# A change to a kernel

A Trainium2 kernel in raw Bass. Each change is traced through the code before it is run; then its result is given, and at the end why.

## The inputs

From the reference program:

~~~python
kernel_name = 'mk_adj_preln_d1_adj_r2_890202'
_drawn_inputs = setup_inputs
def setup_inputs(seed: int=0):
    np.random.seed(seed)
    _w = jnp.asarray
    def _rec_inputs():
        import jax
        import jax.numpy as jnp
        _gk = jax.random.key(seed)
        x = -0.0005207 + 1.001 * jax.random.normal(jax.random.fold_in(_gk, 1), (8192, 128), jnp.float32)
        _a = jax.random.bernoulli(jax.random.fold_in(_gk, 2), 0.000976562, (8192, 8192))
        _a = jnp.logical_or(_a, jnp.swapaxes(_a, -1, -2))
        _a = jnp.logical_or(_a, jnp.eye(8192, dtype=bool))
        _af = _a.astype(jnp.float32)
        _af = _af * jax.random.uniform(jax.random.fold_in(_gk, 3), (8192, 8192), jnp.float32, 0.05, 1)
        adj = _af
        return (x, adj)
    x, adj = _rec_inputs()
    def _L0_gnn_setup():
        import jax, jax.numpy as jnp
        import numpy as np
        N = 8192
        IN_DIM = 128
        OUT_DIM = 128
        def _message(X, A, W):
            deg = jnp.sum(A, axis=1, keepdims=True)
            A_norm = A / jnp.where(deg > 0, deg, 1.0)
            return A_norm @ X @ W
        key = jax.random.key(seed)
        k1, k2, k3, k4 = jax.random.split(key, 4)
        X = jax.random.normal(k1, (N, IN_DIM), dtype=jnp.float32)
        A = jax.random.uniform(k2, (N, N), dtype=jnp.float32)
        W_in = jax.random.normal(k3, (IN_DIM, OUT_DIM), dtype=jnp.float32) / np.sqrt(IN_DIM)
        W_out = jax.random.normal(k4, (IN_DIM, OUT_DIM), dtype=jnp.float32) / np.sqrt(IN_DIM)
        return {'X': X, 'A': A, 'W_in': W_in, 'W_out': W_out}
    _L0_gnn_all = _L0_gnn_setup()
    _L0_gnn_in = {k: v for k, v in _L0_gnn_all.items() if k in ('W_in', 'W_out')}
    del _L0_gnn_all
    return {'x': x, 'adj': adj, 'L0_gnn_W_in': _L0_gnn_in['W_in'], 'L0_gnn_W_out': _L0_gnn_in['W_out']}
def setup_inputs(seed=0):
    import zlib
    import numpy as np
    out = dict(_drawn_inputs(seed))
    spreads = {}
    factors = {}
    for name, (base, spread) in spreads.items():
        noise = np.random.default_rng([zlib.crc32(name.encode()), seed]).standard_normal(out[name].shape)
        drawn = base * np.exp(spread * noise) if base else spread * noise
        out[name] = jnp.asarray(drawn.astype(out[name].dtype))
    for name, factor in factors.items():
        out[name] = (out[name] * factor).astype(out[name].dtype)
    return out
~~~

## The kernel

This version passes the check below. Lines that stand in the diff are not repeated here, as marked.

~~~python
from contextlib import ExitStack
# ... lines 2 to 7 stand in the diff
    F32R = mybir.dt.float32r
    ALU = mybir.AluOpType
    ACT = mybir.ActivationFunctionType
    AX = mybir.AxisListType
    N, D = x.shape
    Q = 4
# ... lines 14 to 28 stand in the diff
            return ctx.enter_context(nc.sbuf_tensor(name, shape, dt))
        def pb(name):
# ... lines 31 to 37 stand in the diff
        w_in_sb = sb("w_in_sb", [P, D])
        w_out_sb = sb("w_out_sb", [P, D])
# ... lines 40 to 52 stand in the diff
        var_eps = sb("var_eps", [P, TILES])
        std = sb("std", [P, TILES])
        rstd = sb("rstd", [P, TILES])
        tmp = sb("tmp", [P, Q])
        tmp2 = sb("tmp2", [P, Q])
# ... lines 58 to 70 stand in the diff
        chunk_var = sem("chunk_var")
        chunk_std = sem("chunk_std")
        chunk_norm = sem("chunk_norm")
        chunk_hi = sem("chunk_hi")
# ... lines 75 to 82 stand in the diff
        col_used = sem("col_used")
        acc2_added = sem("acc2_added")
        out1_copied = sem("out1_copied")
        proj_ready = sem("proj_ready")
# ... lines 87 to 122 stand in the diff
            pool.wait_ge(ident_zeroed, 1)
# ... lines 124 to 268 stand in the diff
                dve.wait_ge(h_step, H_STEPS * c + 2 * Q)
                nc.vector.tensor_scalar(var_eps[:, tiles], mean_var[:, tiles, 1], LN_EPS, None,
                                        ALU.add).then_inc(chunk_var, 1)
            def chunk_normalise(c):
                tiles = slice(Q * c, Q * c + Q)
                dve.wait_ge(chunk_std, c + 1)
                steps = N_STEPS * c
                nc.vector.reciprocal(rstd[:, tiles], std[:, tiles]).then_inc(norm_step, 1)
                dve.wait_ge(norm_step, steps + 1)
                nc.vector.tensor_tensor(tmp[:, :], rstd[:, tiles], rstd[:, tiles], ALU.mult).then_inc(norm_step, 1)
                dve.wait_ge(norm_step, steps + 2)
                nc.vector.tensor_tensor(tmp2[:, :], tmp[:, :], var_eps[:, tiles], ALU.mult).then_inc(norm_step, 1)
                dve.wait_ge(norm_step, steps + 3)
                nc.vector.tensor_scalar(tmp[:, :], tmp2[:, :], -0.5, 1.5, ALU.mult, ALU.add).then_inc(norm_step, 1)
                dve.wait_ge(norm_step, steps + 4)
# ... lines 284 to 290 stand in the diff
                tiles = slice(Q * c, Q * c + Q)
                dve.wait_ge(chunk_hi, c + 1)
# ... lines 293 to 300 stand in the diff
                                        ALU.add).then_inc(acc2_added, 1)
            def guard(deg, step, count):
                nc.vector.tensor_scalar(tmp[:, :], deg, 0.0, None, ALU.max).then_inc(step, 1)
                dve.wait_ge(step, count + 1)
                nc.vector.scalar_tensor_tensor(tmp2[:, :], deg, 0.0, tmp[:, :], ALU.is_le, ALU.add).then_inc(step, 1)
                dve.wait_ge(step, count + 2)
                nc.vector.reciprocal(rdeg[:, :], tmp2[:, :]).then_inc(step, 1)
                dve.wait_ge(step, count + 3)
# ... lines 309 to 366 stand in the diff
            add_out2(LAST, BLOCKS - 1)
            finish_chunk(BLOCKS - 2, LAST + BLOCKS - 2)
            finish_rows(LAST, LAST + BLOCKS - 1)
            finish_chunk(BLOCKS - 1, LAST + BLOCKS)
def kernel(**inputs):
    import numpy as _np
    import concourse.bacc as _bacc
    from concourse import mybir as _mybir
    from concourse.bass_utils import run_bass_kernel_spmd as _run
    nc = _bacc.Bacc("TRN2", target_bir_lowering=False, num_devices=1)
    arrays, args = {}, []
    for name in ("x", "adj", "L0_gnn_W_in", "L0_gnn_W_out"):
        a = _np.ascontiguousarray(inputs[name])
        arrays[f"in_{name}"] = a
        args.append(nc.dram_tensor(f"in_{name}", a.shape, _mybir.dt.from_np(a.dtype), kind="ExternalInput").ap())
    shape = inputs["x"].shape
    args.append(nc.dram_tensor("out_0", shape, _mybir.dt.float32, kind="ExternalOutput").ap())
    gnn_layer_kernel(nc, *args)
    r = _run(nc, [arrays], core_ids=[0])
    return r.results[0]["out_0"]
~~~

## The check

Each version is built for the chip and then run in the instruction-level simulator with its race detector on. The run must end, and the outputs must be finite and agree with the reference within bounds. A version can fail by a data race, a semaphore race, a deadlock, NaN or inf, wrong values, a read of memory that it has not written, or a refusal by the build. The simulator fills memory that was never written with NaN and refuses most reads of bytes that still belong to an earlier tile. The race detector takes semaphore waits and drains, with what follows from them, as order. Queue order serves between TensorE's matmuls and transposes, except in the row-tile case below; on another engine it does not order a compute instruction's write after an earlier compute instruction's read, whatever the distance. It also counts as data races, when nothing orders them, two engines on one PSUM bank and 32-partition quadrant, reads included; two matmuls from different row tiles of one tiling mode into one bank and quadrant; and two Pool instructions in which different Q7 cores both read or both write the same 16 partitions, the cores being counted from each operand's start partition. A wait on an engine's compute instruction covers its earlier compute instructions. Most reads of SBUF or PSUM bytes last written under another tensor's name are refused, padding included.

## Change 1, to the kernel above

~~~diff
--- before.py
+++ after.py
@@ -2,6 +2,7 @@
 import concourse.bass as bass
 from concourse import mybir
 P = 128
+S = 32
 LN_EPS = 1e-5
 def gnn_layer_kernel(nc: bass.Bass, x: bass.AP, adj: bass.AP, w_in: bass.AP, w_out: bass.AP, out: bass.AP):
     F32 = mybir.dt.float32
@@ -14,15 +15,23 @@
     BW = Q * P
     PANELS = N // BW
     BLOCKS = N // BW
+    PAIRS = BLOCKS // 2
     TILES = N // P
-    UP = Q * BLOCKS
-    RAW = 4
+    UNITS = Q * BLOCKS
+    HALF = UNITS // 2
+    PAIR = 2 * Q
+    BUFS = 2
     RING = 4
     AHEAD = 2
-    assert D == P and PANELS == BLOCKS and BLOCKS % RAW == 0 and UP % RING == 0
-    x_tiles = x.rearrange("(t p) d -> p t d", p=P)
-    out_tiles = out.rearrange("(t p) d -> p t d", p=P)
-    adj_panels = adj.rearrange("(n q p) c -> n p q c", q=Q, p=P)
+    LAST = PANELS - 1
+    H_STEPS = 2 * Q
+    N_STEPS = 5
+    assert D == P and PANELS == BLOCKS and PAIRS % BUFS == 0 and UNITS % RING == 0
+    x_chunks = x.rearrange("(k p c) d -> k p (c d)", p=P, c=Q)
+    out_chunks = out.rearrange("(k p c) d -> k p (c d)", p=P, c=Q)
+    adj_panels = adj.rearrange("(n p c) j -> n p c j", p=P, c=Q)
+    adj_squares = adj.rearrange("(n i r) j -> n r i j", i=BW // S, r=S)
+    y_dram = nc.dram_tensor("y_rows", [PANELS, P, Q * D], F32, kind="Internal").ap()
     ctx = ExitStack()
     with ctx:
         def sb(name, shape, dt=F32):
@@ -31,7 +40,6 @@
             return ctx.enter_context(nc.psum_tensor(name, [P, BW], F32))
         def sem(name):
             return ctx.enter_context(nc.semaphore(name))
-        xy = sb("xy", [P, TILES, D])
         h_hi = sb("h_hi", [P, TILES, D], F32R)
         h_lo = sb("h_lo", [P, TILES, D], F32R)
         acc2 = sb("acc2", [P, N])
@@ -40,13 +48,18 @@
         ident = sb("ident", [P, P])
         colsum = sb("colsum", [P, TILES, PANELS])
         rowsum = sb("rowsum", [P, Q, BLOCKS])
-        raw = sb("raw", [P, RAW, Q, BW])
+        even = sb("even", [P, BUFS, Q, BW])
+        odd = sb("odd", [P, BUFS, Q, BW])
+        squares = sb("squares", [P, BUFS, BW // S, P])
+        col_t = sb("col_t", [P, 2, BW])
         row_hi = sb("row_hi", [P, RING, BW], F32R)
         row_lo = sb("row_lo", [P, RING, BW], F32R)
         col_hi = sb("col_hi", [P, RING, BW], F32R)
         col_lo = sb("col_lo", [P, RING, BW], F32R)
         hp_hi = sb("hp_hi", [P, Q, D], F32R)
         hp_lo = sb("hp_lo", [P, Q, D], F32R)
+        chunk = sb("chunk", [P, 2, Q, D])
+        rows = sb("rows", [P, Q, D])
         out1_sb = sb("out1_sb", [P, BW])
         stats = sb("stats", [P, Q, 6])
         mean_var = sb("mean_var", [P, TILES, 2])
@@ -58,13 +71,20 @@
         row_deg = sb("row_deg", [P, Q])
         col_deg = sb("col_deg", [P, Q])
         rdeg = sb("rdeg", [P, Q])
-        tr = [pb(f"tr{i}") for i in range(RING)]
+        norm = out1_sb[:, :].rearrange("p (q d) -> p q d", q=Q)
+        tr = [pb("tr0"), pb("tr1")]
         out2 = [pb("out2a"), pb("out2b")]
         out1 = pb("out1")
         proj = pb("proj")
-        x_loaded = [sem(f"x_loaded{c}") for c in range(BLOCKS)]
+        x_loaded = [sem("x_loaded0"), sem("x_loaded1")]
         w_loaded = sem("w_loaded")
-        raw_loaded = [sem(f"raw_loaded{r}") for r in range(RAW)]
+        even_loaded = [sem("even_loaded0"), sem("even_loaded1")]
+        odd_loaded = [sem("odd_loaded0"), sem("odd_loaded1")]
+        squares_loaded = [sem("squares_loaded0"), sem("squares_loaded1")]
+        rows_loaded = sem("rows_loaded")
+        y_stored = sem("y_stored")
+        y_loaded = [sem("y_loaded0"), sem("y_loaded1")]
+        out_stored = [sem("out_stored0"), sem("out_stored1")]
         ident_zeroed = sem("ident_zeroed")
         ident_ready = sem("ident_ready")
         acc2_zeroed = sem("acc2_zeroed")
@@ -75,8 +95,10 @@
         chunk_h = sem("chunk_h")
         hp_copied = sem("hp_copied")
         transposed = sem("transposed")
+        col_t_done = sem("col_t_done")
         row_hi_done = sem("row_hi_done")
-        row_lo_done = sem("row_lo_done")
+        row_lo_dve = sem("row_lo_dve")
+        row_lo_pool = sem("row_lo_pool")
         col_hi_done = sem("col_hi_done")
         col_lo_done = sem("col_lo_done")
         row_used = sem("row_used")
@@ -87,36 +109,50 @@
         proj_used = sem("proj_used")
         rowsum_read = sem("rowsum_read")
         h_step, norm_step, row_step, col_step = sem("h_step"), sem("norm_step"), sem("row_step"), sem("col_step")
-        out_stored = sem("out_stored")
-        norm = out1_sb[:, :].rearrange("p (q d) -> p q d", q=Q)
         block = ctx.enter_context(nc.Block())
         def wait(eng, semaphore, value):
             if not isinstance(value, int) or value > 0:
                 eng.wait_ge(semaphore, value)
-        LAST = PANELS - 1
-        H_STEPS = 2 * Q
-        N_STEPS = 5
+        def first_panel(p):
+            return isinstance(p, int) and p == 0
+        def on_pool(p, k):
+            return first_panel(p) or k % 2 == 1
+        def row_lo_count(p, k):
+            if first_panel(p):
+                return 0, k + 1
+            return HALF * p + (k + 2) // 2, HALF * (p + 1) + (k + 1) // 2
+        def loads_of_slot(p, m):
+            return PAIRS // BUFS * p + m // BUFS + 1
+        def row_tile(k):
+            source = even if k % PAIR < Q else odd
+            return source[:, k // PAIR % BUFS, k % Q, :]
+        def col_tile(k):
+            return 2 * (k // PAIR) + k % 2, k % PAIR // 2
+        def tile_columns(cols, c):
+            return cols.rearrange("p (i c) -> p c i", c=Q)[:, c]
         @block.sync
         def _(sp):
-            def load_x(c):
-                sp.dma_start(xy[:, Q * c:Q * c + Q, :], x_tiles[:, Q * c:Q * c + Q, :]).then_inc(x_loaded[c], 16)
-            def load_blocks(p):
-                for b in range(BLOCKS):
-                    wait(sp, transposed, UP * p + Q * (b - RAW + 1))
-                    wait(sp, row_lo_done, UP * p + Q * (b - RAW + 1))
-                    if isinstance(p, int) and p == 0 and b + 2 < BLOCKS:
-                        load_x(b + 2)
-                    src = adj_panels[p] if isinstance(p, int) else adj_panels[bass.ds(p, 1)].rearrange("a p q c -> (a p) q c")
-                    sp.dma_start(raw[:, b % RAW], src[:, :, BW * b:BW * b + BW]).then_inc(raw_loaded[b % RAW], 16)
-            load_x(0)
-            load_x(1)
-            load_blocks(0)
+            def load_pairs(p):
+                for m in range(PAIRS):
+                    slot = m % BUFS
+                    before = PAIR * (m - BUFS)
+                    col = 2 * m * BW
+                    for semaphore, count in zip((row_lo_dve, row_lo_pool), row_lo_count(p, before + Q - 1)):
+                        wait(sp, semaphore, count)
+                    wait(sp, transposed, HALF * p + Q * (m - BUFS + 1))
+                    sp.dma_start(even[:, slot], adj_panels[p][:, :, col:col + BW]).then_inc(even_loaded[slot], 16)
+                    wait(sp, col_t_done, HALF * p + Q * (m - BUFS + 1))
+                    for a in range(Q):
+                        quad = col + BW + P * a
+                        sp.dma_start(squares[S * a:S * a + S, slot], adj_squares[p][:, :, quad:quad + P]
+                                     ).then_inc(squares_loaded[slot], 16)
+                    for semaphore, count in zip((row_lo_dve, row_lo_pool), row_lo_count(p, before + PAIR - 1)):
+                        wait(sp, semaphore, count)
+                    sp.dma_start(odd[:, slot], adj_panels[p][:, :, col + BW:col + 2 * BW]
+                                 ).then_inc(odd_loaded[slot], 16)
+            load_pairs(0)
             with sp.Fori(1, PANELS) as p:
-                load_blocks(p)
-            for c in range(BLOCKS):
-                sp.wait_ge(proj_used, LAST + c + 1 if c < BLOCKS - 1 else PANELS + BLOCKS)
-                sp.dma_start(out_tiles[:, Q * c:Q * c + Q, :], xy[:, Q * c:Q * c + Q, :]).then_inc(out_stored, 16)
-            sp.wait_ge(out_stored, 16 * BLOCKS)
+                load_pairs(p)
         @block.gpsimd
         def _(pool):
             nc.gpsimd.memset(ident[:, :], 0.0).then_inc(ident_zeroed, 1)
@@ -124,145 +160,202 @@
             nc.gpsimd.affine_select(out=ident[:, :], in_=ident[:, :], compare_op=ALU.not_equal, fill=1.0, base=0,
                                     pattern=[[-1, P]], channel_multiplier=1).then_inc(ident_ready, 1)
             nc.gpsimd.memset(acc2[:, :], 0.0).then_inc(acc2_zeroed, 1)
-            def copy_panel_h(p):
-                for q in range(Q):
-                    wait(pool, row_used, UP * (p - 1) + UP - Q + q + 1)
-                    pool.wait_ge(chunk_h, p + 1)
-                    nc.gpsimd.tensor_copy(hp_hi[:, q:q + 1, :], h_hi[:, bass.ds(Q * p + q, 1), :]).then_inc(hp_copied, 1)
-                    nc.gpsimd.tensor_copy(hp_lo[:, q:q + 1, :], h_lo[:, bass.ds(Q * p + q, 1), :]).then_inc(hp_copied, 1)
-            copy_panel_h(0)
+            def split_units(p):
+                for k in range(UNITS):
+                    if on_pool(p, k):
+                        pool.wait_ge(row_hi_done, UNITS * p + k + 1)
+                        nc.gpsimd.tensor_tensor(row_lo[:, k % RING, :], row_tile(k),
+                                                row_hi[:, k % RING, :].bitcast(F32), ALU.subtract
+                                                ).then_inc(row_lo_pool, 1)
+            split_units(0)
             with pool.Fori(1, PANELS) as p:
-                copy_panel_h(p)
+                split_units(p)
         @block.tensor
         def _(pe):
-            def transpose(q, b, t):
-                return nc.tensor.transpose(tr[q % RING][:, P * t:P * t + P], raw[:, b % RAW, t, P * q:P * q + P],
+            def transpose(k, t):
+                source = even[:, k // PAIR % BUFS, t, :]
+                return nc.tensor.transpose(tr[k // 2 % 2][:, P * t:P * t + P], tile_columns(source, col_tile(k)[1]),
                                            ident[:, :])
-            def wait_transpose(p, b, q):
-                wait(pe, col_lo_done, UP * p + Q * b + q - RING + 1)
-                if q == 0:
-                    pe.wait_ge(raw_loaded[b % RAW], 16 * (BLOCKS // RAW * p + b // RAW + 1))
-            def project(rhs, lhs):
-                for q in range(Q):
-                    last = nc.tensor.matmul(proj[:, P * q:P * q + P], lhs[:, P * q:P * q + P], rhs[:, :],
-                                            start=True, stop=True)
-                last.then_inc(proj_ready, 1)
+            def wait_transpose(p, k):
+                wait(pe, col_lo_done, UNITS * p + k - 3)
+                if k % PAIR == 0:
+                    pe.wait_ge(even_loaded[k // PAIR % BUFS], 16 * loads_of_slot(p, k // PAIR))
             def project_panel(p, used):
                 pe.wait_ge(out1_copied, p + 1)
                 wait(pe, proj_used, used)
-                project(w_in_sb, out1_sb)
+                for q in range(Q):
+                    last = nc.tensor.matmul(proj[:, P * q:P * q + P], out1_sb[:, P * q:P * q + P], w_in_sb[:, :],
+                                            start=True, stop=True)
+                last.then_inc(proj_ready, 1)
             def project_chunk(c, used):
                 pe.wait_ge(acc2_added, BLOCKS * LAST + c + 1)
                 pe.wait_ge(proj_used, used)
-                project(w_out_sb, acc2[:, BW * c:BW * c + BW])
-            def multiply_blocks(p, first=False, last=False):
-                for b in range(BLOCKS):
-                    if not first and b == 1:
+                for q in range(Q):
+                    last = nc.tensor.matmul(proj[:, P * q:P * q + P], tile_columns(acc2[:, BW * c:BW * c + BW], q),
+                                            w_out_sb[:, :], start=True, stop=True)
+                last.then_inc(proj_ready, 1)
+            def multiply_units(p, last=False):
+                first = first_panel(p)
+                for k in range(UNITS):
+                    unit = UNITS * p + k
+                    b, q, slot = k // Q, k % Q, k % RING
+                    if k == Q and not first:
                         project_panel(p - 1, p - 1)
-                    if last and b >= 2:
-                        project_chunk(b - 2, PANELS - 1 + b - 2)
-                    for q in range(Q):
-                        unit = UP * p + Q * b + q
-                        ahead = Q * b + q + AHEAD
-                        transposes = not last or ahead < UP
-                        if transposes:
-                            ap, ab, aq = (p, ahead // Q, ahead % Q) if ahead < UP else (p + 1, 0, ahead - UP)
-                            wait_transpose(ap, ab, aq)
-                            transpose(aq, ab, 0)
-                        pe.wait_ge(row_lo_done, unit + 1)
-                        if b == 0:
-                            pe.wait_ge(hp_copied, 2 * (Q * p + q + 1))
-                        if q == 0:
-                            wait(pe, acc2_added, BLOCKS * p + b - 1)
-                        slot = q % RING
-                        o2 = out2[b % 2][:, :]
-                        nc.tensor.matmul(o2, hp_hi[:, q, :], row_hi[:, slot, :], start=q == 0, stop=False)
-                        if transposes:
-                            transpose(aq, ab, 1)
-                        nc.tensor.matmul(o2, hp_hi[:, q, :], row_lo[:, slot, :], start=False, stop=False)
-                        if transposes:
-                            transpose(aq, ab, 2)
-                        nc.tensor.matmul(o2, hp_lo[:, q, :], row_hi[:, slot, :], start=False,
-                                         stop=q == Q - 1).then_inc(row_used, 1)
-                        if transposes:
-                            transpose(aq, ab, 3).then_inc(transposed, 1)
-                        pe.wait_ge(col_lo_done, unit + 1)
-                        if b == 0 and q == 0:
-                            wait(pe, out1_copied, p)
-                        if first and q == 0:
-                            pe.wait_ge(chunk_h, b + 1)
-                        t = Q * b + q
-                        o1 = out1[:, :]
-                        nc.tensor.matmul(o1, h_hi[:, t, :], col_hi[:, slot, :], start=t == 0, stop=False)
-                        nc.tensor.matmul(o1, h_hi[:, t, :], col_lo[:, slot, :], start=False, stop=False)
-                        nc.tensor.matmul(o1, h_lo[:, t, :], col_hi[:, slot, :], start=False,
-                                         stop=t == TILES - 1).then_inc(col_used, 1)
+                    if q == 0 and last and b >= 2:
+                        project_chunk(b - 2, LAST + b - 2)
+                    ahead = k + AHEAD
+                    transposes = k % 2 == 0 and not (last and ahead >= UNITS)
+                    if transposes:
+                        wait_transpose(*((p, ahead) if ahead < UNITS else (p + 1, ahead - UNITS)))
+                        transpose(ahead % UNITS, 0)
+                    if on_pool(p, k):
+                        pe.wait_ge(row_lo_pool, row_lo_count(p, k)[1])
+                    else:
+                        pe.wait_ge(row_lo_dve, row_lo_count(p, k)[0])
+                    if b == 0:
+                        pe.wait_ge(hp_copied, 2 * (Q * p + q + 1))
+                    if q == 0:
+                        wait(pe, acc2_added, BLOCKS * p + b - 1)
+                    o2 = out2[b % 2][:, :]
+                    nc.tensor.matmul(o2, hp_hi[:, q, :], row_hi[:, slot, :], start=q == 0, stop=False)
+                    if transposes:
+                        transpose(ahead % UNITS, 1)
+                    nc.tensor.matmul(o2, hp_hi[:, q, :], row_lo[:, slot, :], start=False, stop=False)
+                    if transposes:
+                        transpose(ahead % UNITS, 2)
+                    nc.tensor.matmul(o2, hp_lo[:, q, :], row_hi[:, slot, :], start=False,
+                                     stop=q == Q - 1).then_inc(row_used, 1)
+                    if transposes:
+                        transpose(ahead % UNITS, 3).then_inc(transposed, 1)
+                    pe.wait_ge(col_lo_done, unit + 1)
+                    if k == 0:
+                        wait(pe, out1_copied, p)
+                    c, tile = col_tile(k)
+                    t = Q * c + tile
+                    if first:
+                        pe.wait_ge(chunk_h, c + 1)
+                    o1 = out1[:, :]
+                    nc.tensor.matmul(o1, h_hi[:, t, :], col_hi[:, slot, :], start=k == 0, stop=False)
+                    nc.tensor.matmul(o1, h_hi[:, t, :], col_lo[:, slot, :], start=False, stop=False)
+                    nc.tensor.matmul(o1, h_lo[:, t, :], col_hi[:, slot, :], start=False,
+                                     stop=k == UNITS - 1).then_inc(col_used, 1)
             pe.wait_ge(ident_ready, 1)
             pe.wait_ge(w_loaded, 32)
-            for q in range(AHEAD):
-                wait_transpose(0, 0, q)
-                for t in range(Q - 1):
-                    transpose(q, 0, t)
-                transpose(q, 0, Q - 1).then_inc(transposed, 1)
-            multiply_blocks(0, first=True)
+            wait_transpose(0, 0)
+            for t in range(Q - 1):
+                transpose(0, t)
+            transpose(0, Q - 1).then_inc(transposed, 1)
+            multiply_units(0)
             with pe.Fori(1, LAST) as p:
-                multiply_blocks(p)
-            multiply_blocks(LAST, last=True)
-            project_chunk(BLOCKS - 2, PANELS - 1 + BLOCKS - 2)
-            project_panel(LAST, PANELS - 1 + BLOCKS - 1)
-            project_chunk(BLOCKS - 1, PANELS + BLOCKS - 1)
+                multiply_units(p)
+            multiply_units(LAST, last=True)
+            project_chunk(BLOCKS - 2, LAST + BLOCKS - 2)
+            project_panel(LAST, LAST + BLOCKS - 1)
+            project_chunk(BLOCKS - 1, LAST + BLOCKS)
         @block.scalar
         def _(act):
-            act.dma_start(w_in_sb[:, :], w_in).then_inc(w_loaded, 16)
-            act.dma_start(w_out_sb[:, :], w_out).then_inc(w_loaded, 16)
+            def flat(tiles):
+                return tiles.rearrange("p q d -> p (q d)")
+            def load_x(c):
+                wait(act, chunk_norm, c - 1)
+                act.dma_start(flat(chunk[:, c % 2]), x_chunks[c]).then_inc(x_loaded[c % 2], 16)
+            def load_rows(p):
+                wait(act, y_stored, 16 * p)
+                act.dma_start(flat(rows[:, :, :]), x_chunks[p]).then_inc(rows_loaded, 16)
+            def store_y(p):
+                act.wait_ge(proj_used, p + 1)
+                act.dma_start(y_dram[p], flat(rows[:, :, :])).then_inc(y_stored, 16)
+            def load_y(c):
+                wait(act, out_stored[c % 2], 16 * (c // 2))
+                act.dma_start(flat(chunk[:, c % 2]), y_dram[c]).then_inc(y_loaded[c % 2], 16)
+            def store_out(c):
+                act.wait_ge(proj_used, LAST + c + 1 if c < BLOCKS - 1 else PANELS + BLOCKS)
+                done = chunk[:, c % 2] if c < BLOCKS - 1 else rows[:, :, :]
+                act.dma_start(out_chunks[c], flat(done)).then_inc(out_stored[c % 2], 16)
             def chunk_sqrt(c):
+                tiles = slice(Q * c, Q * c + Q)
                 act.wait_ge(chunk_var, c + 1)
-                tiles = slice(Q * c, Q * c + Q)
                 nc.scalar.activation(std[:, tiles], var_eps[:, tiles], ACT.Sqrt).then_inc(chunk_std, 1)
             def chunk_relu(c):
                 act.wait_ge(chunk_norm, c + 1)
                 nc.scalar.activation(h_hi[:, Q * c:Q * c + Q, :], norm, ACT.Relu).then_inc(chunk_hi, 1)
-            def split_units(p, first=False):
-                for b in range(BLOCKS):
-                    for q in range(Q):
-                        unit = UP * p + Q * b + q
-                        slot = q % RING
-                        if q == 0:
-                            act.wait_ge(raw_loaded[b % RAW], 16 * (BLOCKS // RAW * p + b // RAW + 1))
-                        if b == 0 and q == 0:
-                            wait(act, rowsum_read, p)
-                        wait(act, row_used, unit - RING + 1)
-                        nc.scalar.activation(row_hi[:, slot, :], raw[:, b % RAW, q, :], ACT.Copy,
-                                             accum_out=rowsum[:, q, b:b + 1]).then_inc(row_hi_done, 1)
-                        act.wait_ge(transposed, unit + 1)
-                        wait(act, col_used, unit - RING + 1)
-                        t = Q * b + q
-                        nc.scalar.activation(col_hi[:, slot, :], tr[slot][:, :], ACT.Copy,
-                                             accum_out=colsum[:, t, bass.ds(p, 1)]).then_inc(col_hi_done, 1)
-                        if first and q == 1 and b + 2 < BLOCKS:
-                            chunk_sqrt(b + 2)
-                        if first and q == 2 and b + 1 < BLOCKS:
-                            chunk_relu(b + 1)
-                        if not first and b == 0 and q == 1:
-                            copy_out1(p - 1)
             def copy_out1(p):
-                act.wait_ge(col_used, UP * p + UP)
+                act.wait_ge(col_used, UNITS * p + UNITS)
                 wait(act, proj_ready, p)
                 nc.scalar.activation(out1_sb[:, :], out1[:, :], ACT.Copy).then_inc(out1_copied, 1)
-            chunk_sqrt(0)
-            chunk_relu(0)
-            chunk_sqrt(1)
-            split_units(0, first=True)
-            with act.Fori(1, PANELS) as p:
+            def split_units(p, last=False):
+                first = first_panel(p)
+                for k in range(UNITS):
+                    unit = UNITS * p + k
+                    b, q, slot, m = k // Q, k % Q, k % RING, k // PAIR
+                    if q == 0:
+                        loaded = (even_loaded, odd_loaded)[b % 2][m % BUFS]
+                        act.wait_ge(loaded, 16 * loads_of_slot(p, m))
+                    if k == 0:
+                        wait(act, rowsum_read, p)
+                    wait(act, row_used, unit - RING + 1)
+                    nc.scalar.activation(row_hi[:, slot, :], row_tile(k), ACT.Copy,
+                                         accum_out=rowsum[:, q, b:b + 1]).then_inc(row_hi_done, 1)
+                    if k % 2 == 0:
+                        act.wait_ge(transposed, HALF * p + k // 2 + 1)
+                        source = tr[k // 2 % 2][:, :]
+                    else:
+                        act.wait_ge(col_t_done, HALF * p + k // 2 + 1)
+                        source = col_t[:, k // 2 % 2, :]
+                    wait(act, col_used, unit - RING + 1)
+                    c, tile = col_tile(k)
+                    nc.scalar.activation(col_hi[:, slot, :], source, ACT.Copy,
+                                         accum_out=colsum[:, Q * c + tile, bass.ds(p, 1)]).then_inc(col_hi_done, 1)
+                    if first:
+                        if q == 0 and b + 2 < BLOCKS:
+                            if b + 4 < BLOCKS:
+                                load_x(b + 4)
+                        if q == 2 and b + 2 < BLOCKS:
+                            chunk_relu(b + 2)
+                        if q == 3 and b + 3 < BLOCKS:
+                            chunk_sqrt(b + 3)
+                    else:
+                        if k == 1:
+                            copy_out1(p - 1)
+                        if b == 3 and q == 0:
+                            store_y(p - 1)
+                        if b == 5 and q == 0:
+                            load_rows(p)
+                    if last:
+                        if b == 0 and q == 2:
+                            load_y(0)
+                            load_y(1)
+                        if b >= 3 and q == 1:
+                            store_out(b - 3)
+                        if b >= 3 and q == 3:
+                            load_y(b - 1)
+            load_x(0)
+            load_x(1)
+            act.dma_start(w_in_sb[:, :], w_in).then_inc(w_loaded, 16)
+            act.dma_start(w_out_sb[:, :], w_out).then_inc(w_loaded, 16)
+            load_rows(0)
+            for c in range(2):
+                chunk_sqrt(c)
+                chunk_relu(c)
+                load_x(c + 2)
+            chunk_sqrt(2)
+            split_units(0)
+            with act.Fori(1, LAST) as p:
                 split_units(p)
+            split_units(LAST, last=True)
             copy_out1(LAST)
+            for c in range(BLOCKS - 3, BLOCKS):
+                store_out(c)
+            act.wait_ge(out_stored[0], 16 * BLOCKS // 2)
+            act.wait_ge(out_stored[1], 16 * BLOCKS // 2)
+            act.wait_ge(y_stored, 16 * LAST)
         @block.vector
         def _(dve):
             def chunk_stats(c):
                 tiles = slice(Q * c, Q * c + Q)
-                dve.wait_ge(x_loaded[c], 16)
-                for q in range(Q):
-                    nc.vector.bn_stats(stats[:, q, :], xy[:, Q * c + q, :]).then_inc(h_step, 1)
+                dve.wait_ge(x_loaded[c % 2], 16 * (c // 2 + 1))
+                for q in range(Q):
+                    nc.vector.bn_stats(stats[:, q, :], chunk[:, c % 2, q, :]).then_inc(h_step, 1)
                 dve.wait_ge(h_step, H_STEPS * c + Q)
                 for q in range(Q):
                     nc.vector.bn_aggr(mean_var[:, Q * c + q, :], stats[:, q, :]).then_inc(h_step, 1)
@@ -284,7 +377,7 @@
                 nc.vector.tensor_tensor(tmp2[:, :], rstd[:, tiles], tmp[:, :], ALU.mult).then_inc(norm_step, 1)
                 dve.wait_ge(norm_step, steps + 5)
                 for q in range(Q):
-                    last = nc.vector.tensor_scalar(norm[:, q, :], xy[:, Q * c + q, :], mean_var[:, Q * c + q, 0:1],
+                    last = nc.vector.tensor_scalar(norm[:, q, :], chunk[:, c % 2, q, :], mean_var[:, Q * c + q, 0:1],
                                                    tmp2[:, q:q + 1], ALU.subtract, ALU.mult)
                 last.then_inc(chunk_norm, 1)
             def chunk_low(c):
@@ -293,8 +386,8 @@
                 nc.vector.scalar_tensor_tensor(h_lo[:, tiles, :], norm, 0.0, h_hi[:, tiles, :].bitcast(F32),
                                                ALU.max, ALU.subtract).then_inc(chunk_h, 1)
             def add_out2(p, b):
-                dve.wait_ge(row_used, UP * p + Q * b + Q)
-                if b == 0 and isinstance(p, int) and p == 0:
+                dve.wait_ge(row_used, UNITS * p + Q * b + Q)
+                if b == 0 and first_panel(p):
                     dve.wait_ge(acc2_zeroed, 1)
                 cols = slice(BW * b, BW * b + BW)
                 nc.vector.tensor_tensor(acc2[:, cols], out2[b % 2][:, :], acc2[:, cols],
@@ -309,58 +402,83 @@
             def sum_rows():
                 nc.vector.tensor_reduce(row_deg[:, :], rowsum[:, :, :], AX.X, ALU.add).then_inc(rowsum_read, 1)
             def finish_rows(p, uses):
+                dve.wait_ge(rows_loaded, 16 * (p + 1))
                 dve.wait_ge(rowsum_read, p + 1)
                 guard(row_deg[:, :], row_step, 3 * p)
                 dve.wait_ge(proj_ready, uses + 1)
                 for q in range(Q):
-                    tile = xy[:, bass.ds(Q * p + q, 1), :]
-                    part = proj[:, P * q:P * q + P].rearrange("p (a d) -> p a d", a=1)
-                    last = nc.vector.scalar_tensor_tensor(tile, part, rdeg[:, q:q + 1], tile, ALU.mult, ALU.add)
+                    last = nc.vector.scalar_tensor_tensor(rows[:, q, :], proj[:, P * q:P * q + P], rdeg[:, q:q + 1],
+                                                          rows[:, q, :], ALU.mult, ALU.add)
                 last.then_inc(proj_used, 1)
             def finish_chunk(c, uses):
-                dve.wait_ge(col_hi_done, UP * LAST + Q * c + Q)
+                dve.wait_ge(col_hi_done, UNITS * LAST + PAIR * (c // 2 + 1))
                 nc.vector.tensor_reduce(col_deg[:, :], colsum[:, Q * c:Q * c + Q, :], AX.X, ALU.add).then_inc(col_step, 1)
                 dve.wait_ge(col_step, 4 * c + 1)
                 guard(col_deg[:, :], col_step, 4 * c + 1)
                 dve.wait_ge(proj_ready, uses + 1)
-                dve.wait_ge(proj_used, uses)
-                for q in range(Q):
-                    tile = xy[:, Q * c + q, :]
+                if c < BLOCKS - 1:
+                    dve.wait_ge(y_loaded[c % 2], 16 * (c // 2 + 1))
+                else:
+                    dve.wait_ge(proj_used, uses)
+                for q in range(Q):
+                    tile = chunk[:, c % 2, q, :] if c < BLOCKS - 1 else rows[:, q, :]
                     last = nc.vector.scalar_tensor_tensor(tile, proj[:, P * q:P * q + P], rdeg[:, q:q + 1], tile,
                                                           ALU.mult, ALU.add)
                 last.then_inc(proj_used, 1)
-            def split_units(p, first=False, last=False):
-                for b in range(BLOCKS):
-                    for q in range(Q):
-                        unit = UP * p + Q * b + q
-                        slot = q % RING
+            def copy_h(p, q):
+                wait(dve, row_used, UNITS * p - Q + q + 1)
+                dve.wait_ge(chunk_h, p + 1)
+                nc.vector.tensor_copy(hp_hi[:, q:q + 1, :], h_hi[:, bass.ds(Q * p + q, 1), :]).then_inc(hp_copied, 1)
+                nc.vector.tensor_copy(hp_lo[:, q:q + 1, :], h_lo[:, bass.ds(Q * p + q, 1), :]).then_inc(hp_copied, 1)
+            def transpose_odd(p, k):
+                slot = k // PAIR % BUFS
+                if k % PAIR == 1:
+                    dve.wait_ge(squares_loaded[slot], 16 * Q * loads_of_slot(p, k // PAIR))
+                tile = squares[:, slot].rearrange("p i (s c) -> p c i s", c=Q)[:, col_tile(k)[1]]
+                nc.vector.transpose(col_t[:, k // 2 % 2, :].rearrange("p (t m) -> p m t", t=Q),
+                                    tile).then_inc(col_t_done, 1)
+            def split_units(p, last=False):
+                first = first_panel(p)
+                for k in range(UNITS):
+                    unit = UNITS * p + k
+                    b, q, slot = k // Q, k % Q, k % RING
+                    if k % 2 == 0:
+                        wait(dve, col_hi_done, unit - 2)
+                        wait(dve, col_lo_done, unit - 2)
+                        transpose_odd(p, k + 1)
+                    if b == 0:
+                        copy_h(p, q)
+                    if not on_pool(p, k):
                         dve.wait_ge(row_hi_done, unit + 1)
-                        nc.vector.tensor_tensor(row_lo[:, slot, :], raw[:, b % RAW, q, :],
-                                                row_hi[:, slot, :].bitcast(F32), ALU.subtract).then_inc(row_lo_done, 1)
-                        dve.wait_ge(col_hi_done, unit + 1)
-                        nc.vector.tensor_tensor(col_lo[:, slot, :], tr[slot][:, :],
-                                                col_hi[:, slot, :].bitcast(F32), ALU.subtract).then_inc(col_lo_done, 1)
-                        if q == 1 and b > 0:
-                            add_out2(p, b - 1)
-                        if q == 1 and b == 0 and not first:
-                            add_out2(p - 1, BLOCKS - 1)
-                        if first:
-                            if q == 0 and b + 2 < BLOCKS:
-                                chunk_stats(b + 2)
-                            if q == 1 and b + 1 < BLOCKS:
-                                chunk_normalise(b + 1)
-                            if q == 3 and b + 1 < BLOCKS:
-                                chunk_low(b + 1)
-                        elif b == 1 and q == 3:
-                            finish_rows(p - 1, p - 1)
-                        if last and b >= 2 and q == 3:
-                            finish_chunk(b - 2, LAST + b - 2)
+                        nc.vector.tensor_tensor(row_lo[:, slot, :], row_tile(k), row_hi[:, slot, :].bitcast(F32),
+                                                ALU.subtract).then_inc(row_lo_dve, 1)
+                    dve.wait_ge(col_hi_done, unit + 1)
+                    source = tr[k // 2 % 2][:, :] if k % 2 == 0 else col_t[:, k // 2 % 2, :]
+                    nc.vector.tensor_tensor(col_lo[:, slot, :], source, col_hi[:, slot, :].bitcast(F32),
+                                            ALU.subtract).then_inc(col_lo_done, 1)
+                    if q == 1 and b > 0:
+                        add_out2(p, b - 1)
+                    if k == 1 and not first:
+                        add_out2(p - 1, BLOCKS - 1)
+                    if first:
+                        if q == 1 and b + 2 < BLOCKS:
+                            chunk_normalise(b + 2)
+                        if q == 2 and b + 3 < BLOCKS:
+                            chunk_stats(b + 3)
+                        if q == 3 and b + 2 < BLOCKS:
+                            chunk_low(b + 2)
+                    elif b == 1 and q == 3:
+                        finish_rows(p - 1, p - 1)
+                    if last and b >= 2 and q == 3:
+                        finish_chunk(b - 2, LAST + b - 2)
                 sum_rows()
-            chunk_stats(0)
-            chunk_normalise(0)
-            chunk_low(0)
-            chunk_stats(1)
-            split_units(0, first=True)
+            dve.sem_inc(row_lo_dve, HALF)
+            for c in range(2):
+                chunk_stats(c)
+                chunk_normalise(c)
+                chunk_low(c)
+            chunk_stats(2)
+            split_units(0)
             with dve.Fori(1, LAST) as p:
                 split_units(p)
             split_units(LAST, last=True)
~~~

### Trace

1. Hunks in order.
- Constants: `S`, `PAIRS`, `UNITS`=64, `HALF`=32, `PAIR`=8, `BUFS`=2. With N=8192: BW=512, PANELS=BLOCKS=16, PAIRS=8, TILES=64.
- Row layout becomes `(k p c)`: partition p holds four consecutive rows. `adj_squares` views and DRAM `y_dram` are new.
- Buffers: `xy` and `raw` go; `even`, `odd`, `squares`, `col_t`, `chunk`, `rows` come. PSUM `tr` shrinks to 2.
- Semaphores: per-slot load semaphores, `col_t_done`, `row_lo_dve`, `row_lo_pool`, `y_stored`, `y_loaded`, `out_stored` pair.
- SP loads pairs; Pool takes the odd `row_lo` units, and in panel 0 all of them; PE transposes even units; ACT issues the x, y and output DMAs; DVE transposes odd units and copies `hp`.

2. Space per partition. Removed: xy 32 KiB, raw 32 KiB. Added: even 16, odd 16, squares 2*16*128*4=16, col_t 4, chunk 4, rows 2 = 58 KiB. SBUF shrinks. PSUM is 2+2+1+1=6 banks.

3. Is the column mapping consistent? Row tile q of panel p holds rows 512p+4i+q, and h tile Q*c+q holds the same rows since x is loaded with `(k p c)`. Column block c, tile t means columns 512c+4i+t. `tile_columns(source, t)` rearranges "p (i c) -> p c i" and picks t: 128 columns of step 4. The PE output is [128 columns, 128 rows of row tile t], at `P*t`. Thus col_hi's free position is row tile t, partition i. out1 [D, 512] is projected as `out1_sb[:, P*q:...]` for q; rows[:, q] matches 512p+4i+q.

4. out2's free axis is natural columns 0..511 of block b; `acc2` is natural, and `project_chunk` uses step-4 columns q. chunk[:, q] matches.

5. Unit order: k%8<4 is block 2m from even, else block 2m+1 from odd, so b=k//Q agrees. `col_tile`: even k gives c=2m, tile (k%8)//2; odd k gives c=2m+1. Every (c, tile) occurs once. `transpose` always uses `even`, correct for even k.

6. DVE transpose layout. `squares[S*a:S*a+S, slot]` has shape [32, 16, 128], fed from `adj_squares[p]` = [r=32, i=16, j], columns col+512+128a. So squares partition 32a+r, i, j' holds A[512p+32i+r, 512(2m+1)+128a+j']. The view "p i (s c) -> p c i s" at c=t gives [P, 16, 32] with element j'=4s+t. A 32x32 block transpose per i yields out partition 32a+s, block i, position r = A[512p+32i+r, 512c+128a+4s+t]. Column index 4(32a+s)+t: partition 32a+s, correct. Output must put row 32i+r at free position (row%4)*128+row//4. With r=4μ+τ, row=4(8i+μ)+τ, giving position τ*128+8i+μ. The output view "p (t m) -> p m t" walks m=0..127, t=0..3, linear index 4m+t = row = 32i+r. So linear order matches when the output is streamed in order. Input shape is [P,16,32], output [P,128,4].

7. Are those shapes legal? Each has 512 elements; the innermost output run is 4, input 32. Whether the builder's `transpose` demands equal shapes, or 32-wide blocks over a flattened free axis, is not stated; the Trainium skill says that 32x32 blocks transpose independently and that both dims are to be divisible by 32. fp32 output into SBUF is used. This remains a question.

8. SP slot reuse. m=0, p=0: before=-16; `row_lo_count(0,-13)` returns (0,-12), skipped. m=2: before=0, even slot: (0,4): Pool finished k=0..3. transposed >= 4*(1)=4: even units 0,2,4,6, all transposes from that pair. ACT's reads of even precede `row_lo` by `row_hi_done`. Squares wait: col_t_done>=4. Odd: row_lo count k=7 gives pool 8. Fine.
For p=1, m=0: before=-16, count k=-13: (32+(-11)//2, 64+(-12)//2) = (32-6, 64-6) = (26,58). DVE starts with `sem_inc(row_lo_dve, HALF)`=32, so 26 passes; pool 58: panel 0 ended at 64 and unit k=48+3=51 is the 52nd. Needed 52; 58 over-waits. Is it deadlocking? Pool reaches 58 at unit 57 of panel 0, all of whose loads (pair 7) precede p=1 in SP order. No block. For p=2, m=0: dve 32*2-6=58, from base 32 plus panel 1's 26: even units 0..50, which covers k=50. pool 32*3-6=90=64+26: odd units to 51. Exact. transposed 32p-4: pairs up to 5 of the prior panel, 4 per pair: 24+32(p-1)=32p-8 needed; Q*(0-2+1)=-4 means pair 6's? For m=2, 4 is units through pair 0; for m=0, -4 is through pair 6 of 8, which is 28 = seven pairs, pairs 0..6, and slot 0 holds pair 6. Correct. Rechecking row_lo: pair 6 covers k=48..55, and k=51 is its even half: consistent.

9. Does SP deadlock on even before odd? even pair 2 waits for pair 0's transposes and row_lo; squares for col_t; odd for k<8. Units only need pairs 0 and 1 then. Lookahead transpose of unit 16 (pair 2) sits at k=14, and Pool/DVE finish k<8 without it. Clear.

10. Semaphore increments on a load slot: four `squares` DMAs share one semaphore, and DVE waits for 64*count. The next load of the slot comes only after col_t_done through that pair, itself after the wait; sums are full. `even_loaded` alike: SP waits on row_lo, which follows ACT's wait; PE's wait on the same is covered by `transposed`.

11. x loads. ACT: load_x(0), load_x(1) (waits chunk_norm c-1=0: none). Loop c=0: sqrt, relu, load_x(2) waiting chunk_norm>=1: buffer 0's last read is norm. Good. load_x(c) waits c-1, meaning chunks 0..c-2 are normalised. In `split_units`, b=0: load_x(4) needs chunk_norm 3; chunk_normalise(2) is DVE at b=0,q=1, needing chunk_std 3 (chunk_sqrt(2) done before). 12. Does chunk_norm reach 3 in time? The prologue on DVE runs chunk_normalise for c=0 and c=1 only (`for c in range(2):`), then `chunk_stats(2)`; chunk_norm is 2. The only later increment to 3 comes from `if q == 1 and b + 2 < BLOCKS: chunk_normalise(b + 2)` at k=1. At k=1 DVE first runs `dve.wait_ge(col_hi_done, unit + 1)`, that is col_hi_done >= 2, ahead of the normalise. ACT supplies col_hi_done: at k=0 it issues col_hi (count 1), then, since q==0 and b=0, calls `load_x(4)`, whose `wait(act, chunk_norm, c - 1)` asks for 3. The k=1 activations follow in the same ACT stream. ACT needs chunk_norm 3, DVE needs col_hi_done 2, and each comes only after the other's wait.

13. Can something else raise either count? `chunk_norm` is incremented only in `chunk_normalise`, and `col_hi_done` only by ACT's col_hi. The one manual increment is `dve.sem_inc(row_lo_dve, HALF)`. The Python branch is taken at p=0 because `first_panel(0)` is true, and b+4=4<16. `wait` skips only values not above 0, so 3 is emitted. The cycle is closed on every schedule.

14. Does execution get as far as ACT k=0? chunk_sqrt(0) awaits chunk_var 1 from chunk_stats(0), which awaits x_loaded0 16: loaded. chunk_relu(0) awaits norm 1; chunk_low(0) awaits chunk_hi 1; load_x(2) awaits norm 1. For c=1, load_x(3) awaits norm 2, met. chunk_sqrt(2) needs chunk_stats(2), met by load_x(2). Row_hi 0 needs even_loaded; col_hi 0 needs transposed 1 from the PE prologue. All arrive, then ACT halts.

15. Remaining places, briefly. `norm` aliases `out1_sb`; copy_out1(0) comes in panel 1, after chunk_low(15). col_t's two slots are guarded by `col_hi_done`/`col_lo_done` at unit-2. `store_y` is followed by `load_rows`, which waits y_stored 16*p; `load_y` for the last pass covers panels up to 14, and chunk 15 uses `rows`. The Pool subtraction reads and writes SBUF only. No earlier fault appears, apart from the pattern question of step 7, which the printed lines do not settle.

16. Ranking. The ACT–DVE cycle at units 0 and 1 of panel 0 is certain on every schedule and met before any output or panel-1 reuse. The DVE transpose patterns are only an open legality question. The forecast is a deadlock, with ACT held at `load_x(4)` and DVE at `col_hi_done` 2.

Verdict before the run: it deadlocks (chance of passing: 3 in 100).

### Result

The version deadlocked.

~~~text
DeadlockException: Deadlock detected!
simulate(): machine quiescent with 29 timeline(s) still parked — deadlock:
  core 0 I-3375: parked on SemWait { wait: SyncWait { sync_type: semaphore, id: 120, ant_name: Some("chunk_norm"), wait_mode: sem_ge_imm, wait_value: Some(3), wait_reg: None }, receive_overhead_ns: 4 }
  core 0 I-464: parked on SemWait { wait: SyncWait { sync_type: semaphore, id: 126, ant_name: Some("row_hi_done"), wait_mode: sem_ge_imm, wait_value: Some(2), wait_reg: None }, receive_overhead_ns: 35 }
  core 0 I-5229: parked on SemWait { wait: SyncWait { sync_type: semaphore, id: 129, ant_name: Some("col_hi_done"), wait_mode: sem_ge_imm, wait_value: Some(2), wait_reg: None }, receive_overhead_ns: 7 }
[cut]
~~~

## Trying a fix

Step 12 found it: ACT parks on `chunk_norm` 3 in `load_x(4)`, DVE on `col_hi_done` 2 before `chunk_normalise(2)`; the parked `row_hi_done` 2 is Pool waiting for ACT's unit 1. The load belongs after `chunk_relu(b + 2)`, which already waits for that norm count.

~~~diff
--- before.py
+++ after.py
@@ -308,9 +308,8 @@
                                          accum_out=colsum[:, Q * c + tile, bass.ds(p, 1)]).then_inc(col_hi_done, 1)
                     if first:
-                        if q == 0 and b + 2 < BLOCKS:
+                        if q == 2 and b + 2 < BLOCKS:
+                            chunk_relu(b + 2)
                             if b + 4 < BLOCKS:
                                 load_x(b + 4)
-                        if q == 2 and b + 2 < BLOCKS:
-                            chunk_relu(b + 2)
                         if q == 3 and b + 3 < BLOCKS:
                             chunk_sqrt(b + 3)
~~~

ACT now issues units 1 and 2 before it needs `chunk_norm` 3, so DVE reaches `chunk_normalise(2)` at unit 1. `load_x(4)` still lands before `chunk_stats(4)` in block 1 needs it, and the buffer's last reader is still waited for. No count or space changes. The remaining risk is what the early stop hid: the 32x32 transpose patterns of step 7 and the panel loops, whose counts agree on recounting. Chance of passing: 83 in 100.

The patched version passed the check.

The run confirms that the moved load breaks the cycle and that nothing it hid trips the check; the patched version was not run on a chip. The patch cures the fault and adds no wait. It gives up no prefetch that could have worked: at unit 0 of any block the wait asks for `chunk_norm` b + 3, and `chunk_normalise(b + 2)`, which supplies it, stands behind DVE's wait for `col_hi_done` of unit 1 of that block.

## Why change 1 failed

The deciding rule comes from the code: each engine runs its waits in program order, so a wait must not stand ahead of the instruction on which its own supplier depends. Before the change SP issued every x load into its own part of `xy`, with no wait on `chunk_norm`, so no load could hold ACT back. A chip run (not run) would hang too: the Trainium skill's page "Debugging Trainium Hangs" names unsatisfiable semaphore waits as a cause.

The trace in hindsight. The forecast before the first run was right. Steps 12 and 13 decided it, and step 14 rightly showed that execution gets that far.

A slip, mended within its own step: step 8, "24+32(p-1)=32p-8 needed". Pair 6 ends seven pairs, so the need is 28+32(p-1)=32p-4, exactly what the wait asks.

Step 7's doubt about the patterns of `nc.vector.transpose` is settled as far as the check goes: the build accepted them, and the patched version's outputs agree with the reference. No second fault was claimed, and none showed.

To carry over. When a change adds a wait to an engine's stream, find the instruction that supplies the awaited count and check that nothing before it on its own engine waits, directly or through another engine, for work that stands after the new wait. Use real counts, those of the first trip after the prologue included.
